# Router logits computed token-major straight into PSUM, and untracked filler matmuls on the tensor engine at several points of the schedule

A Trainium2 kernel in raw Bass, reviewed for correctness before it was run.

## The reference

~~~python
import numpy as np
import jax
import jax.numpy as jnp
def _softmax(x, axis=-1):
    return jax.nn.softmax(x, axis=axis)
def _gelu(x):
    return jax.nn.gelu(x, approximate=True)
def _silu(x):
    return jax.nn.silu(x)
def _sigmoid(x):
    return jax.nn.sigmoid(x)
def _layernorm(x, axis=-1, eps=1e-05):
    m = jnp.mean(x, axis=axis, keepdims=True)
    v = jnp.var(x, axis=axis, keepdims=True)
    return (x - m) / jnp.sqrt(v + eps)
def _scatter_add(tgt, idx, src, axis=0):
    return tgt.at[idx].add(src)
def _segment_sum(src, seg, n):
    return jax.ops.segment_sum(src, seg, n)
kernel_name = 'mk_macaron_d1_jaxref_r8_b718cc'
def setup_inputs(seed: int=0):
    np.random.seed(seed)
    _w = jnp.asarray
    def _L0_attn_setup():
        import jax, jax.numpy as jnp
        import numpy as np
        import math
        D_MODEL = 128
        N_HEADS = 16
        D_HEAD = D_MODEL // N_HEADS
        MAX_SEQ_LEN = 256
        BASE = 10000.0
        def _rope_tables(L):
            pos = jnp.arange(L, dtype=jnp.float32)[:, None]
            freqs = jnp.exp(-math.log(BASE) * jnp.arange(0, D_HEAD, 2, dtype=jnp.float32) / D_HEAD)
            angles = pos * freqs
            return (jnp.sin(angles), jnp.cos(angles))
        def _apply_rope(x, sin, cos):
            s = sin[None, :, None, :]
            c = cos[None, :, None, :]
            x_even, x_odd = (x[..., ::2], x[..., 1::2])
            rot_even = x_even * c - x_odd * s
            rot_odd = x_even * s + x_odd * c
            return jnp.stack([rot_even, rot_odd], axis=-1).reshape(x.shape)
        key = jax.random.key(seed)
        k0, k1, k2, k3, k4 = jax.random.split(key, 5)
        B, L = (2, 256)
        scale = 1.0 / math.sqrt(D_MODEL)
        return {'x': jax.random.normal(k0, (B, L, D_MODEL), dtype=jnp.float32), 'W_q': jax.random.normal(k1, (D_MODEL, D_MODEL), dtype=jnp.float32) * scale, 'W_k': jax.random.normal(k2, (D_MODEL, D_MODEL), dtype=jnp.float32) * scale, 'W_v': jax.random.normal(k3, (D_MODEL, D_MODEL), dtype=jnp.float32) * scale, 'W_o': jax.random.normal(k4, (D_MODEL, D_MODEL), dtype=jnp.float32) * scale}
    _L0_attn_in = _L0_attn_setup()
    def _L0_ffn_setup():
        import jax, jax.numpy as jnp
        import numpy as np
        B, S, H, F, E = (1, 256, 128, 256, 8)
        def _swiglu(x, wg, wu, wd):
            return jax.nn.silu(x @ wg.T) * (x @ wu.T) @ wd.T
        key = jax.random.key(seed)
        ks = jax.random.split(key, 8)
        sc = 1.0 / np.sqrt(H)
        scf = 1.0 / np.sqrt(F)
        return {'hidden_states': jax.random.normal(ks[0], (B, S, H), jnp.float32), 'gate_w': jax.random.normal(ks[1], (E, H), jnp.float32) * sc, 'shared_gate': jax.random.normal(ks[2], (F, H), jnp.float32) * sc, 'shared_up': jax.random.normal(ks[3], (F, H), jnp.float32) * sc, 'shared_down': jax.random.normal(ks[4], (H, F), jnp.float32) * scf, 'r_gate': jax.random.normal(ks[5], (E, F, H), jnp.float32) * sc, 'r_up': jax.random.normal(ks[6], (E, F, H), jnp.float32) * sc, 'r_down': jax.random.normal(ks[7], (E, H, F), jnp.float32) * scf}
    _L0_ffn_in = _L0_ffn_setup()
    _d = {'L0_attn_x': _L0_attn_in['x'], 'L0_attn_W_q': _L0_attn_in['W_q'], 'L0_attn_W_k': _L0_attn_in['W_k'], 'L0_attn_W_v': _L0_attn_in['W_v'], 'L0_attn_W_o': _L0_attn_in['W_o'], 'L0_ffn_gate_w': _L0_ffn_in['gate_w'], 'L0_ffn_shared_gate': _L0_ffn_in['shared_gate'], 'L0_ffn_shared_up': _L0_ffn_in['shared_up'], 'L0_ffn_shared_down': _L0_ffn_in['shared_down'], 'L0_ffn_r_gate': _L0_ffn_in['r_gate'], 'L0_ffn_r_up': _L0_ffn_in['r_up'], 'L0_ffn_r_down': _L0_ffn_in['r_down']}
    _x0 = _d['L0_attn_x']
    _d['L0_attn_x'] = jax.random.normal(jax.random.fold_in(jax.random.key(seed), 1), (8, 256, 128), dtype=_x0.dtype)
    del _x0
    return _d
def reference(L0_attn_x, L0_attn_W_q, L0_attn_W_k, L0_attn_W_v, L0_attn_W_o, L0_ffn_gate_w, L0_ffn_shared_gate, L0_ffn_shared_up, L0_ffn_shared_down, L0_ffn_r_gate, L0_ffn_r_up, L0_ffn_r_down):
    def _L0_attn_ref(x, W_q, W_k, W_v, W_o):
        import jax, jax.numpy as jnp
        import numpy as np
        import math
        D_MODEL = 128
        N_HEADS = 16
        D_HEAD = D_MODEL // N_HEADS
        MAX_SEQ_LEN = 256
        BASE = 10000.0
        def _rope_tables(L):
            pos = jnp.arange(L, dtype=jnp.float32)[:, None]
            freqs = jnp.exp(-math.log(BASE) * jnp.arange(0, D_HEAD, 2, dtype=jnp.float32) / D_HEAD)
            angles = pos * freqs
            return (jnp.sin(angles), jnp.cos(angles))
        def _apply_rope(x, sin, cos):
            s = sin[None, :, None, :]
            c = cos[None, :, None, :]
            x_even, x_odd = (x[..., ::2], x[..., 1::2])
            rot_even = x_even * c - x_odd * s
            rot_odd = x_even * s + x_odd * c
            return jnp.stack([rot_even, rot_odd], axis=-1).reshape(x.shape)
        B, L, _ = x.shape
        sin, cos = _rope_tables(L)
        q = (x @ W_q.T).reshape(B, L, N_HEADS, D_HEAD)
        k = (x @ W_k.T).reshape(B, L, N_HEADS, D_HEAD)
        v = (x @ W_v.T).reshape(B, L, N_HEADS, D_HEAD)
        q = _apply_rope(q, sin, cos)
        k = _apply_rope(k, sin, cos)
        scores = jnp.einsum('blhd,bshd->bhls', q, k) / math.sqrt(D_HEAD)
        weights = jax.nn.softmax(scores, axis=-1)
        out = jnp.einsum('bhls,bshd->blhd', weights, v).reshape(B, L, D_MODEL)
        return out @ W_o.T
    def _L0_ffn_ref(hidden_states, gate_w, shared_gate, shared_up, shared_down, r_gate, r_up, r_down):
        import jax, jax.numpy as jnp
        import numpy as np
        B, S, H, F, E = (1, 256, 128, 256, 8)
        def _swiglu(x, wg, wu, wd):
            return jax.nn.silu(x @ wg.T) * (x @ wu.T) @ wd.T
        b, s, h = hidden_states.shape
        x = hidden_states.reshape(-1, h)
        shared_out = _swiglu(x, shared_gate, shared_up, shared_down)
        logits = x @ gate_w.T
        top_id = jnp.argmax(logits, axis=-1)
        score = jax.nn.sigmoid(jnp.max(logits, axis=-1))
        xs = x * score[:, None]
        def body(acc, ws):
            wg, wu, wd, e = ws
            xe = jnp.where((top_id == e)[:, None], xs, 0.0)
            return (acc + _swiglu(xe, wg, wu, wd), None)
        acc0 = jnp.zeros_like(x)
        routed_out, _ = jax.lax.scan(body, acc0, (r_gate, r_up, r_down, jnp.arange(E)))
        return (shared_out + routed_out).reshape(b, s, h)
    x = L0_attn_x
    x = x + 0.5 * _L0_ffn_ref(_layernorm(x, axis=-1), L0_ffn_gate_w, L0_ffn_shared_gate, L0_ffn_shared_up, L0_ffn_shared_down, L0_ffn_r_gate, L0_ffn_r_up, L0_ffn_r_down)
    x = x + _L0_attn_ref(_layernorm(x, axis=-1), L0_attn_W_q, L0_attn_W_k, L0_attn_W_v, L0_attn_W_o)
    x = x + 0.5 * _L0_ffn_ref(_layernorm(x, axis=-1), L0_ffn_gate_w, L0_ffn_shared_gate, L0_ffn_shared_up, L0_ffn_shared_down, L0_ffn_r_gate, L0_ffn_r_up, L0_ffn_r_down)
    return x
_drawn_inputs = setup_inputs
def setup_inputs(seed=0):
    import zlib
    import numpy as np
    out = dict(_drawn_inputs(seed))
    spreads = {}
    factors = {}
    for name, (base, spread) in spreads.items():
        noise = np.random.default_rng([zlib.crc32(name.encode()), seed]).standard_normal(out[name].shape)
        drawn = base * np.exp(spread * noise) if base else spread * noise
        out[name] = jnp.asarray(drawn.astype(out[name].dtype))
    for name, factor in factors.items():
        out[name] = (out[name] * factor).astype(out[name].dtype)
    return out
~~~

## The kernel before

This version passed the check below.

Parts that the change does not touch are left out, as marked.

~~~python
from contextlib import ExitStack
import concourse.bass as bass
from concourse import mybir
from concourse.alu_op_type import AluOpType as ALU
import numpy as np
ACT = mybir.ActivationFunctionType
AX = mybir.AxisListType
F32 = mybir.dt.float32
BF16 = mybir.dt.bfloat16
I32 = mybir.dt.int32
U32 = mybir.dt.uint32
P = 128
D = 128
B, L = 8, 256
H, DH = 16, 8
F = 256
E = 8
N = B * L
TILES = N // P
CHUNK = 4
CHUNKS = TILES // CHUNK
SLOT_TILES = TILES + E - 1
LOAD = 4
LOADS = -(-SLOT_TILES // LOAD)
ROW = D + 1
EPS = 1e-5
KROWS = 64
MCOL = 6 * DH
QUADS = H // 4
def build(nc, x_in, wqkv_in, wo_in, wgate_in, shgu_in, shdn_in, rgu_in, rdn_in, tab_in, tabb_in, out):
    ctx = ExitStack()
    with ctx:
        def sb(name, shape, dt):
            return ctx.enter_context(nc.sbuf_tensor(name, shape, dt))
        def sem(name):
            return ctx.enter_context(nc.semaphore(name))
        def sems(name, n):
            return [sem(f"{name}{i}") for i in range(n)]
        x = sb("x", [P, TILES, D], F32)
        wqkv = sb("wqkv", [D, 3 * D], F32)
        wo = sb("wo", [D, D], F32)
        wgate = sb("wgate", [D, 32], F32)
        shgu = sb("shgu", [D, 2 * F], F32)
        shdn = sb("shdn", [P, 2, D], F32)
        rgu = sb("rgu", [D, E * 2 * F], F32)
        rdn = sb("rdn", [P, E * 2 * D], F32)
        tab = sb("tab", [P, TAB_COLS], F32)
        tabb = sb("tabb", [P, TABB_COLS], BF16)
        ident = tab[:, 0:P]
        cos = tab[:, P:P + 2 * DH].rearrange("p (t n) -> p t n", t=2)
        sin = tab[:, P + 2 * DH:P + 4 * DH].rearrange("p (t n) -> p t n", t=2)
        o = P + 4 * DH
        steps128 = tab[:, o:o + 16]
        before = tab[:, o + 16:o + 80].rearrange("p (e f) -> p e f", e=E)
        eminus8 = tab[:, o + 80:o + 88]
        tile_no = tab[:, o + 88:o + 88 + SLOT_TILES]
        token_no = tab[:, o + 88 + SLOT_TILES:o + 88 + SLOT_TILES + TILES]
        spare_no = tab[:, o + 88 + SLOT_TILES + TILES:TAB_COLS]
        identb = tabb[:, 0:P]
        upper = tabb[:, P:2 * P]
        onesb = tabb[:, 2 * P:3 * P]
        stats = sb("stats", [P, TILES, 6], F32)
        meanvar = sb("meanvar", [P, TILES, 2], F32)
        rstd = sb("rstd", [P, TILES], F32)
        neghalf = sb("neghalf", [P, TILES], F32)
        xn = sb("xn", [P, TILES, D], F32)
        xnT = sb("xnT", [D, N], F32)
        lgT = sb("lgT", [P, 512], F32)
        lg = sb("lg", [P, TILES, E], F32)
        top = sb("top", [P, TILES], F32)
        is_top = sb("is_top", [P, TILES, E], F32)
        first_top = sb("first_top", [P, TILES], F32)
        onehot = sb("onehot", [P, TILES, E], F32)
        onehotb = sb("onehotb", [P, TILES, E], BF16)
        tanh_half = sb("tanh_half", [P, TILES], F32)
        score = sb("score", [P, TILES], F32)
        table_use = sb("table_use", [P, 3], F32)
        over = sb("over", [P, E, 16], F32)
        etiles = sb("etiles", [P, E], F32)
        etb = sb("etb", [P, E, E], F32)
        estart128 = sb("estart128", [P, E], F32)
        eend = sb("eend", [P, E], F32)
        slot8 = sb("slot8", [P, TILES, E], F32)
        slotf = sb("slotf", [P, TILES], F32)
# ... lines 85 to 99 left out
        xs_dram = nc.dram_tensor("xs_sorted", (SLOT_TILES * P, ROW), F32, kind="Internal").ap()
        xs_slots = xs_dram.rearrange("(j p) d -> p j d", p=P)
        y_dram = nc.dram_tensor("y_by_token", (N + SLOT_TILES * P, D), F32, kind="Internal").ap()
# ... lines 103 to 116 left out
        negmax = sb("negmax", [P, 2, 2, H], F32)
        mrem = sb("mrem", [P, 2, H // 2], F32)
        probs = sb("probs", [P, 8, 2 * L], F32)
        pvs = sb("pvs", [P, 2, L], F32)
        rden = sb("rden", [P, 16, 2], F32)
        oatt = sb("oatt", [P, 2, D], F32)
        oT = sb("oT", [D, L], F32)
        bank = [ctx.enter_context(nc.psum_tensor(f"bank{i}", [P, 512], F32)) for i in range(8)]
        work, sbank, stbank, pvbank = bank[0:2], bank[2:4], bank[4:7], bank[7]
        x_loaded = sems("x_loaded", CHUNKS)
        gate_loaded = sem("gate_loaded")
        tab_loaded, shw_loaded, rw_loaded, aw_loaded = (sem(n) for n in ("tab_loaded", "shw_loaded", "rw_loaded", "aw_loaded"))
        consts_set, slots_set, slots_cleared = sem("consts_set"), sem("slots_set"), sem("slots_cleared")
        ln_stats, ln_rstd, xn_ready = sem("ln_stats"), sem("ln_rstd"), sem("xn_ready")
        xT_filled, xT_copied = sem("xT_filled"), sem("xT_copied")
        lgT_filled, lgT_copied, lg_filled, lg_copied = (sem(n) for n in ("lgT_filled", "lgT_copied", "lg_filled", "lg_copied"))
        top_ready, tanh_ready, score_ready, onehot_ready = (sem(n) for n in ("top_ready", "tanh_ready", "score_ready", "onehot_ready"))
        rank_filled, slot_ready, xs_ready, scattered = (sem(n) for n in ("rank_filled", "slot_ready", "xs_ready", "scattered"))
        expert_ready = sem("expert_ready")
        sg_filled, su_filled, ssilu, sh_ready, sy_filled, sy_added = (sem(n) for n in ("sg_filled", "su_filled", "ssilu", "sh_ready", "sy_filled", "sy_added"))
        xg_loaded = sems("xg_loaded", LOADS)
        gT_filled, gT_copied, gu_filled, rsilu, rh_ready = (sem(n) for n in ("gT_filled", "gT_copied", "gu_filled", "rsilu", "rh_ready"))
        hT_filled, hT_copied, ry_filled, ys_ready = (sem(n) for n in ("hT_filled", "hT_copied", "ry_filled", "ys_ready"))
        y_scattered, y_loaded = sem("y_scattered"), sems("y_loaded", CHUNKS)
        ffn_added, out_stored = sem("ffn_added"), sem("out_stored")
        dve_step, pool_step = sem("dve_step"), sem("pool_step")
        uses = ["qa", "ka", "qkv0", "qkv1", "back", "mb", "qb", "kb", "oT", "wo", "xT", "ma"]
        lag = dict(qa=1, ka=1, qkv0=2, qkv1=2, back=-1, mb=0, qb=1, kb=1, oT=-1, wo=-1, xT=3, ma=1)
        filled = {n: sem("filled_" + n) for n in uses}
        emptied = {n: sem("emptied_" + n) for n in uses}
        a_stats, a_rstd, a_xn = sem("a_stats"), sem("a_rstd"), sem("a_xn")
        roped, rotated, part1, rem_ready, part2, part3, vx_ready = (sem(n) for n in ("roped", "rotated", "part1", "rem_ready", "part2", "part3", "vx_ready"))
        s_filled, s_reduced, m_split = sem("s_filled"), sem("s_reduced"), sem("m_split")
        st_filled, exp_done, pv_done, pv_copied = sem("st_filled"), sem("exp_done"), sem("pv_done"), sem("pv_copied")
        o_ready = sem("o_ready")
        class Steps:
            def __init__(self, eng, s):
                self.eng, self.s, self.n = eng, s, 0
            def link(self, ins):
                ins.then_inc(self.s, 1)
                self.n += 1
                self.eng.wait_ge(self.s, self.n)
        HH = H // 2
        AHEAD = 4
        class Turn:
# ... lines 162 to 165 left out
            def unit(self, n):
                k = n + H - HH + AHEAD
                b, half, k = (self.i + k // H, k % H // HH, k % HH)
                return (b, half, k) if 0 <= b < B else None
            def early(self, late):
                c = self.i - late - (B - CHUNKS + 1)
                return c if 0 <= c < CHUNKS - 1 else None
        EARLY_TURNED = (2, 4, 10)
        def st_bank(i, h):
            return (H * i + h) % 3
        def attention(turn):
            for i in range(-3, B + 1):
# ... lines 178 to 183 left out
        def _(sp):
            xv = x_in.rearrange("(c i p) d -> c p i d", p=P, i=CHUNK)
            sp.dma_start(x[:, 0:CHUNK, :], xv[0]).then_inc(x_loaded[0], 16)
            sp.dma_start(tab[:], tab_in).then_inc(tab_loaded, 16)
            sp.dma_start(tabb[:], tabb_in).then_inc(tab_loaded, 16)
            sp.dma_start(wgate[:], wgate_in).then_inc(gate_loaded, 16)
            for c in range(1, CHUNKS):
                sp.dma_start(x[:, c * CHUNK:(c + 1) * CHUNK, :], xv[c]).then_inc(x_loaded[c], 16)
            sp.dma_start(shgu[:], shgu_in).then_inc(shw_loaded, 16)
            sp.dma_start(shdn[:], shdn_in).then_inc(shw_loaded, 16)
# ... lines 194 to 199 left out
            for n in range(2):
# ... lines 201 to 210 left out
                for c in range(CHUNKS):
                    sp.dma_start(yg[:, c * CHUNK:(c + 1) * CHUNK, :], yv[c]).then_inc(y_loaded[c], 16)
            ov = out.rearrange("(c i p) d -> c p i d", p=P, i=CHUNK)
            for c in range(CHUNKS):
                sp.wait_ge(ffn_added, TILES + (c + 1) * CHUNK)
                sp.dma_start(ov[c], x[:, c * CHUNK:(c + 1) * CHUNK, :]).then_inc(out_stored, 16)
            sp.wait_ge(out_stored, 16 * CHUNKS)
        @block.gpsimd
# ... lines 219 to 338 left out
        def _(act):
            a = nc.scalar
            def copy_chunk(n, c):
                act.wait_ge(xT_filled, n * CHUNKS + c + 1)
                a.copy(xnT[:, c * 512:(c + 1) * 512], bank[2 + c % 2][:]).then_inc(xT_copied, 1)
            def ffn(n):
                for c in range(CHUNKS - 1 if n else 0, CHUNKS):
                    copy_chunk(n, c)
                def silu(c):
# ... lines 348 to 350 left out
                    for k in range(2):
                        ins = a.activation(sgate[:, k, :], bank[2 + k][:], ACT.Silu)
                        ins.then_inc(ssilu, 1)
                act.wait_ge(top_ready, n + 1)
                a.activation(tanh_half[:], top[:], ACT.Tanh, scale=0.5).then_inc(tanh_ready, 1)
                act.wait_ge(score_ready, n + 1)
                for i in range(TILES):
# ... lines 358 to 363 left out
                def copy_gT(j):
                    act.wait_ge(gT_filled, r + j + 1)
                    a.copy(xgT[:, j % 2, :], bank[j % 2][:, 0:P]).then_inc(gT_copied, 1)
                def turn(j, u, has):
                    if has(1):
                        act.wait_ge(gu_filled, r + j + 2)
                        if r + j + 1 >= 2:
                            act.wait_ge(rh_ready, r + j)
                        a.activation(rsg[:, 1 - u, :], bank[3 - u][:, 0:F], ACT.Silu).then_inc(rsilu, 1)
                    if has(3):
                        copy_gT(j + 3)
                    if has(0):
                        act.wait_ge(hT_filled, r + j + 1)
                        if r + j >= 2:
                            act.wait_ge(ry_filled, r + j - 1)
                        a.copy(rhT[:, u, :, :].rearrange("p k s -> p (k s)"), bank[4 + u][:, 0:2 * P]).then_inc(hT_copied, 1)
                copy_gT(0)
                copy_gT(1)
                routed(turn)
            def turn(T):
# ... lines 384 to 396 left out
                def copy_queries(name):
# ... lines 398 to 400 left out
                    a.copy(qT[w][:, h0:h0 + 4, :].rearrange("p r s -> p (r s)"),
                        work[uses.index(name) % 2][:].bitcast(BF16)).then_inc(emptied[name], 1)
                def part(t, rows, src, into, ready, done):
                    act.wait_ge(ready, 2 * (i + 2) + t + 1)
                    if ready is rotated and i >= 0:
# ... lines 406 to 413 left out
                for n in range(H):
# ... lines 415 to 434 left out
                    if n == 13 and T.m:
                        copy_queries("ma")
                    if i == B and n in EARLY_TURNED:
                        copy_chunk(1, EARLY_TURNED.index(n))
                        if n >= HH:
                            a.activation(table_use[:, 2:3], neghalf[:, 0:1], ACT.Tanh)
# ... lines 441 to 447 left out
        def _(dve):
            v_ = nc.vector
            st = Steps(dve, dve_step)
            def normalise(o_, x_, mv, r_):
                return v_.tensor_scalar(o_, x_, mv, r_, ALU.subtract, ALU.mult)
            def moments(n, c):
                if n == 0:
                    dve.wait_ge(x_loaded[c], 16)
                else:
                    dve.wait_ge(emptied["wo"], 2 * c + 2)
                for i in range(c * CHUNK, (c + 1) * CHUNK):
                    ins = v_.bn_stats(stats[:, i, :], x[:, i, :])
                st.link(ins)
                for i in range(c * CHUNK, (c + 1) * CHUNK):
                    ins = v_.bn_aggr(meanvar[:, i, :], stats[:, i, :])
                ins.then_inc(ln_stats, 1)
            def normalise_chunk(n, c):
                dve.wait_ge(ln_rstd, n * CHUNKS + c + 1)
                for i in range(c * CHUNK, (c + 1) * CHUNK):
                    ins = normalise(xn[:, i, :], x[:, i, :], meanvar[:, i, 0:1], rstd[:, i:i + 1])
                    ins.then_inc(xn_ready, 1)
            def ffn(n):
                for c in range(CHUNKS - 1 if n else 0, CHUNKS):
                    if n or c:
                        moments(n, c)
                    if c and not n:
                        normalise_chunk(n, c - 1)
                normalise_chunk(n, CHUNKS - 1)
                dve.wait_ge(lgT_filled, n + 1)
                v_.tensor_copy(lgT[:], bank[7][:]).then_inc(lgT_copied, 1)
                dve.wait_ge(lg_filled, n + 1)
                src = bank[0][:].rearrange("p (c g k) -> p g c k", c=4, g=4)[:, :, :, 0:E]
                st.link(v_.tensor_copy(lg[:].rearrange("p (g c) e -> p g c e", g=4), src))
                lg_all = lambda a_: a_[:].unsqueeze(2).to_broadcast([P, TILES, E])
                v_.tensor_reduce(top[:], lg[:], AX.X, ALU.max).then_inc(top_ready, 1)
                dve.wait_ge(top_ready, n + 1)
                st.link(v_.tensor_tensor(is_top[:], lg[:], lg_all(top), ALU.is_equal))
                em8 = eminus8.unsqueeze(1).to_broadcast([P, TILES, E])
                st.link(v_.tensor_tensor(is_top[:], is_top[:], em8, ALU.mult))
                st.link(v_.tensor_reduce(first_top[:], is_top[:], AX.X, ALU.min))
                st.link(v_.tensor_tensor(onehot[:], em8, lg_all(first_top), ALU.is_equal))
                v_.tensor_copy(onehotb[:], onehot[:]).then_inc(onehot_ready, 1)
                dve.wait_ge(tanh_ready, n + 1)
                v_.tensor_scalar(score[:], tanh_half[:], 0.5, 0.5, ALU.mult, ALU.add).then_inc(score_ready, 1)
                def shared_hidden(c):
                    k0 = n * CHUNKS + c
                    dve.wait_ge(ssilu, 2 * k0 + 2)
                    if k0 >= 2:
                        dve.wait_ge(sy_filled, k0 - 1)
                    for k in range(2):
                        dve.wait_ge(su_filled, 2 * k0 + k + 1)
                        ins = v_.tensor_tensor(sh[:, c % 2, k, :], sgate[:, k, :], bank[4 + k][:], ALU.mult)
                    ins.then_inc(sh_ready, 1)
                def shared_add(c):
                    dve.wait_ge(sy_filled, n * CHUNKS + c + 1)
                    s = slice(c * CHUNK, (c + 1) * CHUNK)
                    xc = x[:, s, :].rearrange("p i d -> p (i d)")
                    v_.scalar_tensor_tensor(out=xc, in0=bank[6][:], scalar=0.5, in1=xc, op0=ALU.mult, op1=ALU.add).then_inc(sy_added, 1)
                dve.wait_ge(rank_filled, n + 1)
                rank = bank[7][:, 0:(TILES + 1) * E].rearrange("p (i e) -> p i e", e=E)
                st.link(v_.tensor_tensor(over[:], rank[:, TILES, :].unsqueeze(2).to_broadcast([P, E, 16]),
                                         steps128.unsqueeze(1).to_broadcast([P, E, 16]), ALU.is_gt))
                st.link(v_.tensor_reduce(etiles[:], over[:], AX.X, ALU.add))
                st.link(v_.tensor_tensor(etb[:], before, etiles[:].unsqueeze(1).to_broadcast([P, E, E]), ALU.mult))
                st.link(v_.tensor_reduce(estart128[:], etb[:], AX.X, ALU.add))
                st.link(v_.tensor_tensor(slot8[:], rank[:, 0:TILES, :], estart128[:].unsqueeze(1).to_broadcast([P, TILES, E]), ALU.add))
                st.link(v_.tensor_tensor(slot8[:], slot8[:], onehot[:], ALU.mult))
                st.link(v_.tensor_reduce(slotf[:], slot8[:], AX.X, ALU.add))
                v_.tensor_copy(slot[:], slotf[:]).then_inc(slot_ready, 1)
                st.link(v_.scalar_tensor_tensor(out=eend[:], in0=estart128[:], scalar=1.0 / P, in1=etiles[:], op0=ALU.mult, op1=ALU.add))
                st.link(v_.tensor_tensor(ended[:], eend[0:1, :].unsqueeze(1).to_broadcast([1, SLOT_TILES, E]),
                                         tile_no[0:1, :].unsqueeze(2).to_broadcast([1, SLOT_TILES, E]), ALU.is_le))
                st.link(v_.tensor_reduce(expertf[:], ended[:], AX.X, ALU.add))
                st.link(v_.tensor_scalar(expertf[:], expertf[:], float(E - 1), None, ALU.min))
                v_.tensor_copy(expert[:], expertf[:]).then_inc(expert_ready, 1)
                shared_hidden(0)
# ... lines 524 to 528 left out
                def turn(j, u, has):
                    if has(1):
                        dve.wait_ge(rsilu, r + j + 2)
                        if r + j >= 1:
                            dve.wait_ge(hT_filled, r + j)
                        v_.tensor_tensor(rh[:, 1 - u, :], rsg[:, 1 - u, :], bank[3 - u][:, F:2 * F], ALU.mult).then_inc(rh_ready, 1)
                    if has(-1):
                        dve.wait_ge(ry_filled, r + j)
                        v_.tensor_copy(ys[:, j - 1, :], bank[6 + (1 - u)][:, 0:D]).then_inc(ys_ready, 1)
                routed(turn)
                if n:
                    add_experts(n, 0, TILES)
            def add_experts(n, i0, i1):
                if i0 == 0:
                    dve.wait_ge(sy_added, CHUNKS * (n + 1))
                while i0 < i1:
                    i = min(i1, (i0 // CHUNK + 1) * CHUNK)
                    dve.wait_ge(y_loaded[i0 // CHUNK], 16 * (n + 1))
                    v_.scalar_tensor_tensor(out=x[:, i0:i, :], in0=yg[:, i0:i, :], scalar=0.5, in1=x[:, i0:i, :],
                                            op0=ALU.mult, op1=ALU.add).then_inc(ffn_added, i - i0)
                    i0 = i
            def turn(T):
# ... lines 551 to 557 left out
                def maxima(b, half, k):
# ... lines 559 to 561 left out
                    v_.tensor_reduce(negmax[:, w, t, h0 + 2 * pair:h0 + 2 * pair + 2], sbank[k % 2][:].rearrange("p (a s) -> p a s", a=2),
                                     AX.X, ALU.max, negate=True).then_inc(s_reduced, 1)
                def rope(t):
                    name = f"qkv{t}"
# ... lines 566 to 609 left out
                for n in range(H):
# ... lines 611 to 636 left out
                    if n == 15 and T.nx2:
                        dve.wait_ge(a_xn, 2 * (i + 2) + 2)
                        moments_of(4, u)
            st.link(v_.memset(xg[:], 0.0))
            moments(0, 0)
            dve.wait_ge(tab_loaded, 32)
            v_.tensor_copy(xg[:, :, D].bitcast(I32), spare_no).then_inc(slots_set, 1)
            v_.tensor_copy(spare[:], spare_no)
            v_.tensor_copy(xs[:, :, D].bitcast(I32), token_no)
            ffn(0)
            attention(turn)
            ffn(1)
        @block.tensor
        def _(pe):
            t_ = nc.tensor
            def mm(o_, l, r, start=True, stop=True, **k):
                return t_.matmul(o_, l, r, start=start, stop=stop, **k)
            def turn_chunk(n, c):
                pe.wait_ge(xn_ready, (n * CHUNKS + c + 1) * CHUNK)
                if c >= 2:
                    pe.wait_ge(xT_copied, n * CHUNKS + c - 1)
                for i in range(CHUNK):
                    ins = t_.transpose(bank[2 + c % 2][:, i * P:(i + 1) * P], xn[:, c * CHUNK + i, :], ident)
                ins.then_inc(xT_filled, 1)
            def logits(n, c):
                if n == 0 and c == 0:
                    pe.wait_ge(gate_loaded, 16)
                pe.wait_ge(xT_copied, n * CHUNKS + c + 1)
                return mm(bank[7][32 * c:32 * c + 32, :], wgate[:], xnT[:, c * 512:(c + 1) * 512])
            def ffn(n):
                if n == 0:
                    pe.wait_ge(tab_loaded, 32)
                else:
                    pe.wait_ge(emptied["wo"], B)
                    pe.wait_ge(exp_done, 16 * B)
                for c in range(CHUNKS):
                    if c:
                        logits(n, c - 1)
                    if n == 0 or c == CHUNKS - 1:
                        turn_chunk(n, c)
                logits(n, CHUNKS - 1).then_inc(lgT_filled, 1)
                pe.wait_ge(lgT_copied, n + 1)
                for c in range(4):
                    ins = t_.transpose(bank[0][:, c * P:(c + 1) * P], lgT[:, c * P:(c + 1) * P], ident)
                ins.then_inc(lg_filled, 1)
                def shared_gate(c, halves=range(2)):
                    k0 = n * CHUNKS + c
                    if k0:
                        pe.wait_ge(ssilu, 2 * k0)
                    for k in halves:
                        ins = mm(bank[2 + k][:], shgu[:, k * P:(k + 1) * P], xnT[:, c * 512:(c + 1) * 512])
                    if k:
                        ins.then_inc(sg_filled, 1)
                def shared_up(c):
                    k0 = n * CHUNKS + c
                    if k0:
                        pe.wait_ge(sh_ready, k0)
                    for k in range(2):
                        mm(bank[4 + k][:], shgu[:, F + k * P:F + (k + 1) * P], xnT[:, c * 512:(c + 1) * 512]).then_inc(su_filled, 1)
                def shared_down(c):
                    k0 = n * CHUNKS + c
                    pe.wait_ge(sh_ready, k0 + 1)
                    if k0:
                        pe.wait_ge(sy_added, k0)
                    for i in range(CHUNK):
                        for k in range(2):
                            ins = mm(bank[6][:, i * P:(i + 1) * P], sh[:, c % 2, k, i * P:(i + 1) * P], shdn[:, k, :],
                                     start=(k == 0), stop=(k == 1))
                    ins.then_inc(sy_filled, 1)
# ... lines 706 to 708 left out
                pe.wait_ge(onehot_ready, n + 1)
                rank = bank[7][:, 0:(TILES + 1) * E]
                oh = onehotb[:]
                mm(rank[:, 0:TILES * E], upper, oh.rearrange("p i e -> p (i e)"), stop=False, skip_group_check=True)
                for i in range(TILES):
                    w = TILES - i
                    ins = mm(rank[:, (i + 1) * E:].rearrange("p (i e) -> p i e", e=E), onesb,
                             oh[:, i:i + 1, :].to_broadcast([P, w, E]), start=False, stop=(i == TILES - 1), skip_group_check=True)
                ins.then_inc(rank_filled, 1)
                shared_gate(0, [1])
                shared_up(0)
                for c in range(1, CHUNKS):
                    shared_gate(c)
                    shared_down(c - 1)
                    shared_up(c)
                    if c == 2:
                        pe.wait_ge(expert_ready, n + 1)
                        pe.load(expert_regs, expert[0:1, :])
                        experts = [t_.snap(r_, min_val=0, max_val=E - 1) for r_ in expert_regs]
                shared_down(CHUNKS - 1)
                r = n * SLOT_TILES
                if n == 0:
                    pe.wait_ge(rw_loaded, 32)
                def turn_g(j):
                    if j % LOAD == 0 or j < 2:
                        pe.wait_ge(xg_loaded[j // LOAD], 16 * (n + 1))
                    if r + j >= 2:
                        pe.wait_ge(gT_copied, r + j - 1)
                    t_.transpose(bank[j % 2][:, 0:P], xg[:, j, 0:D], ident).then_inc(gT_filled, 1)
                def turn(j, u, has):
                    if has(1):
                        pe.wait_ge(gT_copied, r + j + 2)
                        if r + j >= 1:
                            pe.wait_ge(rh_ready, r + j)
                        mm(bank[3 - u][:], xgT[:, 1 - u, :], rgu[:, bass.ds(experts[j + 1] * (2 * F), 2 * F)]).then_inc(gu_filled, 1)
                    if has(3):
                        turn_g(j + 3)
                    if has(0):
                        pe.wait_ge(rh_ready, r + j + 1)
                        for k in range(2):
                            ins = t_.transpose(bank[4 + u][:, k * P:(k + 1) * P], rh[:, u, k * P:(k + 1) * P], ident)
                        ins.then_inc(hT_filled, 1)
                    if has(-1):
# ... lines 752 to 755 left out
                        for k in range(2):
                            ins = mm(bank[6 + v][:, 0:D], rhT[:, v, k, :], rdn[:, bass.ds(experts[j - 1] * (2 * D) + k * D, D)], start=(k == 0), stop=(k == 1))
                        ins.then_inc(ry_filled, 1)
                turn_g(0)
                turn_g(1)
                routed(turn)
            def turn(T):
                i, u, v = T.i, T.u, T.v
                def work_bank(name):
                    at = uses.index(name)
                    for back in range(2, 3 * len(uses), 2):
                        before_ = uses[(at - back) % len(uses)]
                        seq = i - (back - at + len(uses) - 1) // len(uses) + lag[before_]
                        if 0 <= seq < B:
                            pe.wait_ge(emptied[before_], seq + 1)
                            break
                    return work[at % 2]
                def turn_parts(name):
                    w = u if name == "mb" else v
# ... lines 775 to 800 left out
                def values(b, k):
# ... lines 802 to 807 left out
                    for c in range(2):
                        for g in range(4):
                            h = 4 * k + g
                            ins = mm(pvbank[32 * g:32 * g + 32, f_ * L:(f_ + 1) * L], vx[b % 2][:, c, h, :],
                                     probs[:, h % 8, c * L:(c + 1) * L], start=(s2 == 0 and c == 0), stop=(s2 == 1 and c == 1))
                    ins.then_inc(pv_done, 1)
                def project(t):
                    w = work_bank(f"qkv{t}")
                    if t == 0:
                        pe.wait_ge(emptied["xT"], i + 3)
                    mm(w[:, 0:3 * D], xnT2[:, u, t * P:(t + 1) * P], wqkv[:]).then_inc(filled[f"qkv{t}"], 1)
                def turn_back():
                    w = work_bank("back")
                    pe.wait_ge(pv_copied, i)
                    for c in range(4):
                        ins = t_.transpose(w[:, c * P:(c + 1) * P], pvs[:, c % 2, (c // 2) * P:(c // 2 + 1) * P], ident)
                    ins.then_inc(filled["back"], 1)
                def turn_out():
                    w = work_bank("oT")
                    pe.wait_ge(emptied["back"], i)
                    for t in range(2):
                        ins = t_.transpose(w[:, t * P:(t + 1) * P], oatt[:, t, :], ident)
                    ins.then_inc(filled["oT"], 1)
                def project_out():
                    w = work_bank("wo")
                    pe.wait_ge(emptied["oT"], i)
                    for t in range(2):
                        ins = mm(w[:, t * P:(t + 1) * P], oT[:, t * P:(t + 1) * P], wo[:])
                    ins.then_inc(filled["wo"], 1)
                def turn_normalised():
                    w = work_bank("xT")
                    pe.wait_ge(a_xn, 2 * (i + 3) + 2)
                    for t in range(2):
                        ins = t_.transpose(w[:, t * P:(t + 1) * P], xn2[:, v, t, :], ident)
                    ins.then_inc(filled["xT"], 1)
                for n in range(H):
                    if i == B and n in EARLY_TURNED:
                        pe.wait_ge(s_reduced, H * B)
                        turn_chunk(1, EARLY_TURNED.index(n))
                    if T.e:
                        scores_t(n)
                    if T.unit(n):
                        scores(*T.unit(n))
                    if n == 0 and T.m:
                        pe.wait_ge(part3, 2 * (i + 1) + 2)
                        turn_parts("qa")
                    if n == 1 and T.m:
                        pe.wait_ge(part3, 2 * (i + 1) + 2)
                        turn_parts("ka")
                    if n == 3 and T.pr:
                        project(0)
                    if n == 3 and T.f:
                        values(i - 1, 3)
                    if n == 3 and T.pr:
# ... lines 862 to 864 left out
                    if n == 6 and T.e:
                        pe.wait_ge(m_split, 2 * i + 2)
                        turn_parts("mb")
                        values(i, 0)
                    if n == 7 and T.m:
                        turn_parts("qb")
                    if n == 8 and T.m:
                        turn_parts("kb")
                    if n == 9 and T.e:
                        values(i, 1)
                    if n == 10 and T.f:
                        turn_out()
                    if n == 12 and T.f:
                        project_out()
                    if n == 14 and T.nx:
                        turn_normalised()
                    if n == 15 and T.m:
                        pe.wait_ge(m_split, 2 * (i + 1) + 1)
                        turn_parts("ma")
                    if n == 15 and T.e:
                        values(i, 2)
            expert_regs = [pe.alloc_register(f"expert{k}") for k in range(SLOT_TILES)]
            ffn(0)
            pe.wait_ge(aw_loaded, 32)
            for s_ in (gT_copied, rh_ready, hT_copied, ys_ready):
                pe.wait_ge(s_, SLOT_TILES)
            attention(turn)
            ffn(1)
TAB_COLS = P + 4 * DH + 88 + 2 * SLOT_TILES + TILES
TABB_COLS = 3 * P
def tables():
    f = np.float32
    freqs = np.exp((-np.log(10000.0)).astype(f) * np.arange(0, DH, 2, dtype=f) / f(DH)).astype(f)
    angle = (np.arange(L, dtype=f)[:, None] * freqs).astype(f)
    by_tile = lambda a: a.reshape(2, P, DH).transpose(1, 0, 2).reshape(P, 2 * DH)
    cos = by_tile(np.repeat(np.cos(angle), 2, axis=1))
    sin = by_tile(np.stack([-np.sin(angle), np.sin(angle)], axis=-1))
    row = lambda a: np.tile(np.asarray(a, f).reshape(1, -1), (P, 1))
    tab = np.concatenate([np.eye(P, dtype=f), cos, sin, row(np.arange(16) * P), row(np.tril(np.full((E, E), P), -1)),
                          row(np.arange(E) - E), row(np.arange(SLOT_TILES)),
                          np.arange(N + SLOT_TILES * P, dtype=f).reshape(-1, P).T], axis=1)
    tabb = np.concatenate([np.eye(P), np.triu(np.ones((P, P)), 1), np.ones((P, P))], axis=1)
    return np.ascontiguousarray(tab, f), tabb
def kernel(L0_attn_x, L0_attn_W_q, L0_attn_W_k, L0_attn_W_v, L0_attn_W_o, L0_ffn_gate_w, L0_ffn_shared_gate,
           L0_ffn_shared_up, L0_ffn_shared_down, L0_ffn_r_gate, L0_ffn_r_up, L0_ffn_r_down):
    import ml_dtypes
    import concourse.bacc as bacc
    from concourse.bass_utils import run_bass_kernel_spmd as run
    tab, tabb = tables()
    gate = np.zeros((D, 32), np.float32)
    gate[:, 0:E] = np.transpose(L0_ffn_gate_w)
    cols = lambda *a: np.concatenate([np.transpose(w) for w in a], axis=1)
    two = np.concatenate([np.transpose(L0_ffn_r_gate, (2, 0, 1)), np.transpose(L0_ffn_r_up, (2, 0, 1))], axis=2)
    arrays = {
        "x": np.reshape(L0_attn_x, (N, D)),
        "wqkv": cols(L0_attn_W_q, L0_attn_W_k, L0_attn_W_v),
        "wo": np.transpose(L0_attn_W_o),
        "wgate": gate,
        "shgu": cols(L0_ffn_shared_gate, L0_ffn_shared_up),
        "shdn": np.transpose(np.reshape(np.transpose(L0_ffn_shared_down), (2, P, D)), (1, 0, 2)),
        "rgu": np.reshape(two, (D, E * 2 * F)),
        "rdn": np.reshape(np.transpose(np.reshape(L0_ffn_r_down, (E, D, 2, P)), (3, 0, 2, 1)), (P, E * 2 * D)),
        "tab": tab,
        "tabb": tabb.astype(ml_dtypes.bfloat16),
    }
    arrays = {k: np.ascontiguousarray(v) for k, v in arrays.items()}
    nc = bacc.Bacc("TRN2", target_bir_lowering=False, num_devices=1)
    aps = [nc.dram_tensor("in_" + k, v.shape, mybir.dt.from_np(v.dtype), kind="ExternalInput").ap() for k, v in arrays.items()]
    out = nc.dram_tensor("out_x", (N, D), F32, kind="ExternalOutput").ap()
    build(nc, *aps, out)
    r = run(nc, [{"in_" + k: v for k, v in arrays.items()}], core_ids=[0])
    return np.reshape(r.results[0]["out_x"], (B, L, D))
~~~

## The change

The router logits are now produced with tokens on partitions: each 128-token slice of `xnT` is the stationary operand and the 8-column gate weight streams past it. All 16 tiles land side by side in `bank[7]`, and VectorE reads them there. This removes the padded gate weight, the `lgT`/`lg` copies, four transposes and a PE–VectorE round trip. In addition `idle_products` issues bf16 matmuls, whose results nobody reads, at places where the tensor engine would otherwise wait, so that its clock is already up when real work arrives.

~~~diff
--- before.py
+++ after.py
@@ -38,9 +38,9 @@
             return [sem(f"{name}{i}") for i in range(n)]
         x = sb("x", [P, TILES, D], F32)
         wqkv = sb("wqkv", [D, 3 * D], F32)
         wo = sb("wo", [D, D], F32)
-        wgate = sb("wgate", [D, 32], F32)
+        wgate = sb("wgate", [D, E], F32)
         shgu = sb("shgu", [D, 2 * F], F32)
         shdn = sb("shdn", [P, 2, D], F32)
         rgu = sb("rgu", [D, E * 2 * F], F32)
         rdn = sb("rdn", [P, E * 2 * D], F32)
@@ -64,10 +64,8 @@
         rstd = sb("rstd", [P, TILES], F32)
         neghalf = sb("neghalf", [P, TILES], F32)
         xn = sb("xn", [P, TILES, D], F32)
         xnT = sb("xnT", [D, N], F32)
-        lgT = sb("lgT", [P, 512], F32)
-        lg = sb("lg", [P, TILES, E], F32)
         top = sb("top", [P, TILES], F32)
         is_top = sb("is_top", [P, TILES, E], F32)
         first_top = sb("first_top", [P, TILES], F32)
         onehot = sb("onehot", [P, TILES, E], F32)
@@ -128,9 +126,9 @@
         tab_loaded, shw_loaded, rw_loaded, aw_loaded = (sem(n) for n in ("tab_loaded", "shw_loaded", "rw_loaded", "aw_loaded"))
         consts_set, slots_set, slots_cleared = sem("consts_set"), sem("slots_set"), sem("slots_cleared")
         ln_stats, ln_rstd, xn_ready = sem("ln_stats"), sem("ln_rstd"), sem("xn_ready")
         xT_filled, xT_copied = sem("xT_filled"), sem("xT_copied")
-        lgT_filled, lgT_copied, lg_filled, lg_copied = (sem(n) for n in ("lgT_filled", "lgT_copied", "lg_filled", "lg_copied"))
+        lg_filled = sem("lg_filled")
         top_ready, tanh_ready, score_ready, onehot_ready = (sem(n) for n in ("top_ready", "tanh_ready", "score_ready", "onehot_ready"))
         rank_filled, slot_ready, xs_ready, scattered = (sem(n) for n in ("rank_filled", "slot_ready", "xs_ready", "scattered"))
         expert_ready = sem("expert_ready")
         sg_filled, su_filled, ssilu, sh_ready, sy_filled, sy_added = (sem(n) for n in ("sg_filled", "su_filled", "ssilu", "sh_ready", "sy_filled", "sy_added"))
@@ -472,17 +470,14 @@
                         moments(n, c)
                     if c and not n:
                         normalise_chunk(n, c - 1)
                 normalise_chunk(n, CHUNKS - 1)
-                dve.wait_ge(lgT_filled, n + 1)
-                v_.tensor_copy(lgT[:], bank[7][:]).then_inc(lgT_copied, 1)
                 dve.wait_ge(lg_filled, n + 1)
-                src = bank[0][:].rearrange("p (c g k) -> p g c k", c=4, g=4)[:, :, :, 0:E]
-                st.link(v_.tensor_copy(lg[:].rearrange("p (g c) e -> p g c e", g=4), src))
+                lg = bank[7][:, 0:TILES * E].rearrange("p (i e) -> p i e", e=E)
                 lg_all = lambda a_: a_[:].unsqueeze(2).to_broadcast([P, TILES, E])
-                v_.tensor_reduce(top[:], lg[:], AX.X, ALU.max).then_inc(top_ready, 1)
+                v_.tensor_reduce(top[:], lg, AX.X, ALU.max).then_inc(top_ready, 1)
                 dve.wait_ge(top_ready, n + 1)
-                st.link(v_.tensor_tensor(is_top[:], lg[:], lg_all(top), ALU.is_equal))
+                st.link(v_.tensor_tensor(is_top[:], lg, lg_all(top), ALU.is_equal))
                 em8 = eminus8.unsqueeze(1).to_broadcast([P, TILES, E])
                 st.link(v_.tensor_tensor(is_top[:], is_top[:], em8, ALU.mult))
                 st.link(v_.tensor_reduce(first_top[:], is_top[:], AX.X, ALU.min))
                 st.link(v_.tensor_tensor(onehot[:], em8, lg_all(first_top), ALU.is_equal))
@@ -650,8 +645,11 @@
         def _(pe):
             t_ = nc.tensor
             def mm(o_, l, r, start=True, stop=True, **k):
                 return t_.matmul(o_, l, r, start=start, stop=stop, **k)
+            def idle_products(count, to):
+                for _ in range(count):
+                    mm(to[:, 0:3 * P], identb, tabb[:])
             def turn_chunk(n, c):
                 pe.wait_ge(xn_ready, (n * CHUNKS + c + 1) * CHUNK)
                 if c >= 2:
                     pe.wait_ge(xT_copied, n * CHUNKS + c - 1)
@@ -661,25 +659,25 @@
             def logits(n, c):
                 if n == 0 and c == 0:
                     pe.wait_ge(gate_loaded, 16)
                 pe.wait_ge(xT_copied, n * CHUNKS + c + 1)
-                return mm(bank[7][32 * c:32 * c + 32, :], wgate[:], xnT[:, c * 512:(c + 1) * 512])
+                for i in range(c * CHUNK, (c + 1) * CHUNK):
+                    ins = mm(bank[7][:, i * E:(i + 1) * E], xnT[:, i * P:(i + 1) * P], wgate[:])
+                return ins
             def ffn(n):
                 if n == 0:
                     pe.wait_ge(tab_loaded, 32)
+                    idle_products(10, bank[6])
                 else:
                     pe.wait_ge(emptied["wo"], B)
                     pe.wait_ge(exp_done, 16 * B)
+                    idle_products(6, bank[4])
                 for c in range(CHUNKS):
                     if c:
                         logits(n, c - 1)
                     if n == 0 or c == CHUNKS - 1:
                         turn_chunk(n, c)
-                logits(n, CHUNKS - 1).then_inc(lgT_filled, 1)
-                pe.wait_ge(lgT_copied, n + 1)
-                for c in range(4):
-                    ins = t_.transpose(bank[0][:, c * P:(c + 1) * P], lgT[:, c * P:(c + 1) * P], ident)
-                ins.then_inc(lg_filled, 1)
+                logits(n, CHUNKS - 1).then_inc(lg_filled, 1)
                 def shared_gate(c, halves=range(2)):
                     k0 = n * CHUNKS + c
                     if k0:
                         pe.wait_ge(ssilu, 2 * k0)
@@ -725,8 +723,9 @@
                         pe.wait_ge(expert_ready, n + 1)
                         pe.load(expert_regs, expert[0:1, :])
                         experts = [t_.snap(r_, min_val=0, max_val=E - 1) for r_ in expert_regs]
                 shared_down(CHUNKS - 1)
+                idle_products((28, 20)[n], bank[7])
                 r = n * SLOT_TILES
                 if n == 0:
                     pe.wait_ge(rw_loaded, 32)
                 def turn_g(j):
@@ -842,8 +841,10 @@
                     ins.then_inc(filled["xT"], 1)
                 for n in range(H):
                     if i == B and n in EARLY_TURNED:
                         pe.wait_ge(s_reduced, H * B)
+                        if n == EARLY_TURNED[0]:
+                            idle_products(8, bank[2])
                         turn_chunk(1, EARLY_TURNED.index(n))
                     if T.e:
                         scores_t(n)
                     if T.unit(n):
@@ -876,8 +877,10 @@
                         turn_out()
                     if n == 12 and T.f:
                         project_out()
                     if n == 14 and T.nx:
+                        if i in (-2, -1):
+                            idle_products((20, 10)[i + 2], bank[7])
                         turn_normalised()
                     if n == 15 and T.m:
                         pe.wait_ge(m_split, 2 * (i + 1) + 1)
                         turn_parts("ma")
@@ -887,8 +890,9 @@
             ffn(0)
             pe.wait_ge(aw_loaded, 32)
             for s_ in (gT_copied, rh_ready, hT_copied, ys_ready):
                 pe.wait_ge(s_, SLOT_TILES)
+            idle_products(60, bank[7])
             attention(turn)
             ffn(1)
 TAB_COLS = P + 4 * DH + 88 + 2 * SLOT_TILES + TILES
 TABB_COLS = 3 * P
@@ -910,17 +914,15 @@
     import ml_dtypes
     import concourse.bacc as bacc
     from concourse.bass_utils import run_bass_kernel_spmd as run
     tab, tabb = tables()
-    gate = np.zeros((D, 32), np.float32)
-    gate[:, 0:E] = np.transpose(L0_ffn_gate_w)
     cols = lambda *a: np.concatenate([np.transpose(w) for w in a], axis=1)
     two = np.concatenate([np.transpose(L0_ffn_r_gate, (2, 0, 1)), np.transpose(L0_ffn_r_up, (2, 0, 1))], axis=2)
     arrays = {
         "x": np.reshape(L0_attn_x, (N, D)),
         "wqkv": cols(L0_attn_W_q, L0_attn_W_k, L0_attn_W_v),
         "wo": np.transpose(L0_attn_W_o),
-        "wgate": gate,
+        "wgate": np.transpose(L0_ffn_gate_w),
         "shgu": cols(L0_ffn_shared_gate, L0_ffn_shared_up),
         "shdn": np.transpose(np.reshape(np.transpose(L0_ffn_shared_down), (2, P, D)), (1, 0, 2)),
         "rgu": np.reshape(two, (D, E * 2 * F)),
         "rdn": np.reshape(np.transpose(np.reshape(L0_ffn_r_down, (E, D, 2, P)), (3, 0, 2, 1)), (P, E * 2 * D)),
~~~

## The check

The check is the build for the chip, then a run in the instruction-level simulator with its race detector on. The run must end, and the outputs must be finite and agree with the reference within bounds. The ways it can end:

A. it passes
B. a data race: two accesses to the same memory (SBUF, PSUM or DRAM) that nothing orders, a PSUM bank conflict among them
C. a semaphore race: a wait that different increments can meet, or an increment or clear that is not ordered with a wait and can change what the wait sees
D. deadlock or hang: instructions wait on each other for ever, whether the build finds the cycle, the simulator stops, or the run times out
E. NaN or inf turns up in an output or on the way
F. wrong values: finite, but they differ from the reference by more than the check allows
G. a read of memory that was never written or still holds another tile's data, or an access out of bounds
H. the build refuses the kernel: no space, an operand or instruction that the hardware rules do not allow, or a check of the builder such as low-precision accumulation
I. the chip stops the program with an error

## The review, before the run

**Logits layout.** `mm(bank[7][:, i * E:(i + 1) * E], xnT[:, i * P:(i + 1) * P], wgate[:])` has K=128, M=128 tokens, N=8. `turn_chunk` and `copy_chunk` put tile i at columns i·128 of `xnT`, so partition p, columns 8i..8i+7 hold token i·128+p. The old `"p (g c) e"` order gave the same tile number g·4+c. The host array is now (128, 8), matching `wgate` [D, E], and `np.ascontiguousarray` still follows.

**Start flags.** Sixteen start/stop matmuls share one bank. A start clears written-bits, not data, and no logit accumulates. `shared_down` already opens four groups in turn in `bank[6]` the same way.

**Logits in `bank[7]`.** PE writes, then `logits(n, CHUNKS - 1).then_inc(lg_filled, 1)` on the last matmul. VectorE waits `lg_filled >= n + 1`, with values 1 and 2 over the two FFNs. VectorE reads the bank twice, for `top` and `is_top`. PE overwrites it with `rank` only after `onehot_ready`, which follows the linked `is_top`. The PE work in between, the first half of `shared_gate`, goes to bank 2. `is_top` takes one PSUM operand, the other is in SBUF. `top` is a maximum of the same bits, so equality stays exact.

**Removed `lgT_copied` wait.** It protected PE's read of `lgT` in the transposes, which are gone. The next `bank[0]` write in ffn(1) is `turn_g(0)`, after `onehot_ready` and `expert_ready` from VectorE and `xT_copied` 8 from ScalarE. Both engines are past attention by then. Banks 2 and 3 are free for `shared_gate` because the last `logits` waits for `xT_copied` 4 or 8.

**Filler matmuls, one by one.**
- ffn(0), `bank[6]`: follows `tab_loaded` 32, so `tabb` is present; nobody has used the bank.
- ffn(1), `bank[4]`: follows `exp_done` 16·8 = 128, every exp read of the score banks.
- After `shared_down(CHUNKS - 1)`, `bank[7]`: this overwrites `rank`. VectorE reads rank in `over` and `slot8`, both linked before `expert_ready`. PE waited for that at `c == 2`, earlier in the same stream. Safe in both FFNs.
- Before attention, `bank[7]`: follows `ys_ready` 23, the last copy from banks 6 and 7.
- i = -2 and -1, `bank[7]` as `pvbank`: `values` runs under `T.e` from i = 0, or `T.f` later, so no product is live.
- i = B, n = 2, `bank[2]`: follows `s_reduced` 128. Units satisfy b < 8, so 8·16 reductions are all of them. The following `turn_chunk(1, 0)` writes the same bank anyway.

**Later users of these banks.** Fillers set written-bits on columns 0..383. Each visible next group (`shared_down`, `shared_up`, the expert down-projection, `values`) opens with start, which clears the bank for its quadrants. The rank group needs column block 128..135 clear; its first matmul has start and comes after the logits. Filler-to-real overwrites are PE after PE, and matmuls complete in order, as the Trainium skill's PSUM page says.

**Shapes.** `to[:, 0:3 * P]` is 384 fp32, inside one bank; `tabb` has 384 columns; both operands are bf16.

**Deadlock.** Fillers wait on nothing and signal nothing. The logits round trip is shorter. `Steps` counts dynamically, so dropping one link shifts no constant.

**Names.** `lgT`, the SBUF `lg`, `lgT_filled`, `lgT_copied` and `lg_copied` are gone. All visible uses are gone too; nothing visible waited on `lg_copied`.

**Numerics.** The fp32 products are the same, perhaps summed in another order. Only a near-tie among eight logits could flip an expert, which is very unlikely over 4096 decisions.

**Least trust.** The `bank[7]` fillers deserve it, since that bank serves as logits, rank, expert output and pv in turn. The one after `shared_down` rests wholly on the `expert_ready` wait two trips earlier, and that wait does cover both rank reads.

A 91%, B 4%, C 0.5%, D 0.5%, E 0.5%, F 1.5%, G 0.5%, H 1%, I 0.5%.

Forecast: A

## The result

The version passed the check. It also gave the right result on a Trainium2 chip.

## An earlier try

An earlier version of this change failed with a data race:

~~~text
PsumBankConflict: PSUM bank conflict (core 0): Activation READ(bank3) and the earlier PE WRITE(bank3) both use PSUM bank 3, partitions 0-31, and nothing orders them: the earlier instruction is PE instruction #1511 and engine Activation is only synchronized with PE instructions through #1499. Two engines may not access one 2048-byte PSUM bank within the same 32-partition quadrant at the same time, reads included and whether or not their bytes overlap (here partitions 0-127 on PE and 0-127 on Activation): the bank is one single-ported RAM per partition and the hardware does not arbitrate. On trn2 the NEFF runs to completion and NRT reports TRAINIUM_NC_ERROR_TYPE_PSUM_COLLISION (NRT_EXEC_COMPLETED_WITH_ERR, code 1004), a colliding read can return corrupted data and a colliding Activation or DVE write is mostly dropped; measured for every pairing of a PE write, an Activation read or write and a DVE read or write in one block, clean across quadrants and across banks. Order the two with a semaphore wait, or put them on different banks. (neuron-cc's scheduler fences such pairs, in a pass concourse does not run; Tile serializes the accesses to each PSUM bank.)
[cut]
~~~

From that version to this one:

~~~diff
--- before.py
+++ after.py
@@ -664,18 +664,19 @@
                     ins = mm(bank[7][:, i * E:(i + 1) * E], xnT[:, i * P:(i + 1) * P], wgate[:])
                 return ins
             def ffn(n):
                 if n == 0:
                     pe.wait_ge(tab_loaded, 32)
                     idle_products(10, bank[6])
                 else:
                     pe.wait_ge(emptied["wo"], B)
                     pe.wait_ge(exp_done, 16 * B)
+                    idle_products(6, bank[4])
                 for c in range(CHUNKS):
                     if c:
                         logits(n, c - 1)
                     if n == 0 or c == CHUNKS - 1:
                         turn_chunk(n, c)
                 logits(n, CHUNKS - 1).then_inc(lg_filled, 1)
                 def shared_gate(c, halves=range(2)):
                     k0 = n * CHUNKS + c
                     if k0:
@@ -835,19 +836,20 @@
                 def turn_normalised():
                     w = work_bank("xT")
                     pe.wait_ge(a_xn, 2 * (i + 3) + 2)
                     for t in range(2):
                         ins = t_.transpose(w[:, t * P:(t + 1) * P], xn2[:, v, t, :], ident)
                     ins.then_inc(filled["xT"], 1)
                 for n in range(H):
                     if i == B and n in EARLY_TURNED:
                         pe.wait_ge(s_reduced, H * B)
-                        idle_products(8, bank[3])
+                        if n == EARLY_TURNED[0]:
+                            idle_products(8, bank[2])
                         turn_chunk(1, EARLY_TURNED.index(n))
                     if T.e:
                         scores_t(n)
                     if T.unit(n):
                         scores(*T.unit(n))
                     if n == 0 and T.m:
                         pe.wait_ge(part3, 2 * (i + 1) + 2)
                         turn_parts("qa")
                     if n == 1 and T.m:
~~~

## Which parts matter

Each of these was run through the same check:

- the change without its part at lines 42 to 69 (from `wgate = sb("wgate", [D, 32], F32)`) of the kernel before: was refused by the build ("AssertionError: in_.size() = 1024, out.size() = 4096 in_.shape = (128, 8), out.shape = (128, 32) /   line 938, in kernel: build(nc, *aps, out) /   line 183, in build: @block.sync")

## Why

**The early-turned fillers decide the case.** On i == B with n in `EARLY_TURNED = (2, 4, 10)`, PE transposes chunks 0, 1 and 2. `turn_chunk(1, c)` writes `bank[2 + c % 2]`, so the banks are 2, 3 and 2. ScalarE empties them with `a.copy(xnT[:, c * 512:(c + 1) * 512], bank[2 + c % 2][:])`.

The earlier try issued `idle_products(8, bank[3])` on all three trips, behind only `pe.wait_ge(s_reduced, H * B)`. That wait covers VectorE's reads of the score banks, and it is already met at n = 4 and n = 10.

At n = 4, PE puts chunk 1 into bank 3 and signals `xT_filled`. At n = 10 it wrote fillers to bank 3 without asking whether ScalarE had copied chunk 1. `turn_chunk(1, 2)` does wait for `xT_copied` at 4 + 2 - 1 = 5, but that names chunk 0, and it comes after the fillers.

The report fits: an Activation read of bank 3 with an earlier PE write of bank 3 that nothing orders. By reading the code, only the n = 10 fillers match. The n = 2 and n = 4 fillers precede the `xT_filled` that the chunk 1 copy waits for.

**What repairs it.** `if n == EARLY_TURNED[0]:` leaves one burst, before chunk 0 is turned. ScalarE cannot yet be reading a chunk there. VectorE's 8·16 = 128 reductions are done by `s_reduced`. Chunk 0 then goes to the same bank in PE order, ahead of its own `xT_filled`.

Changing only the bank number to 2 would not have been enough, by reading the code. A bank 2 burst at n = 4 could meet ScalarE's copy of chunk 0 (not run). Bank 3 at n = 2 alone looks safe, since `s_reduced` covers both score banks (not run).

**Filler on bank 7 after `shared_down(CHUNKS - 1)`.** VectorE's rank reads are `over` and `slot8`, both ahead of the increment of `expert_ready`. PE passes `pe.wait_ge(expert_ready, n + 1)` at c == 2, before the filler. The `sh_ready` wait in `shared_down(0)` covers the same reads, because `shared_hidden(0)` comes after `expert_ready` in VectorE's stream; a filler ahead of both waits could meet the rank reads (not run).

**Filler on bank 4 in ffn(1).** It stands after `pe.wait_ge(exp_done, 16 * B)`. Bank 4 is in `stbank`, and that wait counts the exponentials of all eight batches. Whether an earlier wait, in the left-out lines of `values`, already covers the last ones is not shown. The earlier try lacked this filler, so its failure says nothing about it.

**Filler on bank 7 before attention.** It follows the loop that waits for `ys_ready` and three others to reach `SLOT_TILES`, so the expert outputs have been copied out.

**Logits in bank 7.** The last product carries `lg_filled`, and VectorE waits for n + 1. Both VectorE reads precede `onehot_ready`, because `is_top` is linked. PE waits for `onehot_ready` before writing rank, so the removed `lgT_copied` wait is not missed. The sixteen start flags clear written-bits and not data, and no logit accumulates.

**Shapes.** The run with the 32-column `wgate` was refused with `in_.size() = 1024, out.size() = 4096`. It shows that tile and host array must change together, and nothing about ordering.

**Not settled.** No run removes the fillers one at a time. The quoted report does not tie the PE instruction to a trip; that step is by elimination. Nothing shown measures speed, so whether the fillers keep the clock up is open. Some lines in which banks are read are left out.

## On a chip

The chip run gave the right result, so what remains open is speed and margin: no timing is shown. The Trainium skill's PSUM page says reads near the edge of an overlap can come back wrong even without the collision error being raised, so one good chip run does not prove order; that rests on the semaphore waits in the code and on the simulator's race detector.

## The review in hindsight

The forecast was right. The useful step was taking the fillers one by one and naming, for most of them, the wait that closes the earlier reads.

For i = B, n = 2 the review had the right wait: "follows `s_reduced` 128". Its second reason, "The following `turn_chunk(1, 0)` writes the same bank anyway", is weaker. `turn_chunk(1, 0)` waits for `xn_ready` first, after the fillers are issued, so what orders its write need not order theirs.

The review did not mention that ScalarE's `copy_chunk` reads banks 2 and 3 in these trips. Nor did it say that the `n == EARLY_TURNED[0]` guard is what keeps fillers away from those reads. Without the guard, the same `s_reduced` argument would have seemed to hold at n = 4, where it does not.

It placed least trust in the `bank[7]` fillers. It said that the one after `shared_down` rests wholly on the `expert_ready` wait, but the `sh_ready` waits in `shared_down` order the rank reads too. The earlier try failed in the early-turned group instead.

It also left out what frees `bank[7]` of the attention products before the logits of ffn(1). The visible line is `pe.wait_ge(pv_copied, i)` in `turn_back`, and the kernel before wrote its logits to the same bank.

## What to carry to other kernels

A matmul whose result nobody reads is still a write to a PSUM bank, and needs the same ordered release from other engines' reads and writes as a real one, for the whole bank in the quadrants it writes. When such a filler sits inside a loop, check it on each trip: a wait that is already met on a later trip orders nothing new, and the bank may by then hold data another engine is still copying. A wait inside the next helper does not protect a write issued before the helper.
